# A change to a kernel

A Trainium2 kernel in Tile for eight cores. Each change is traced through the code before it is run; then its result is given, and at the end why.

## The inputs

From the reference program:

~~~python
kernel_name = 'mk_conv_attn_hybrid_d2_conv_nchw512_r4_6087c5'
~~~

The reference program's inputs, by name, type and shape, before any split over the cores:

~~~text
x: bfloat16 [32, 128, 32, 32]
L0_conv_gn_w: bfloat16 [128]
L0_conv_gn_b: bfloat16 [128]
L0_conv_qkv_w: bfloat16 [384, 128]
L0_conv_qkv_b: bfloat16 [384]
L0_conv_proj_w: bfloat16 [128, 128]
L0_conv_proj_b: bfloat16 [128]
L1_attn_in_proj_w: bfloat16 [384, 128]
L1_attn_in_proj_b: bfloat16 [384]
L1_attn_out_w: bfloat16 [128, 128]
L1_attn_out_b: bfloat16 [128]
L1_attn_ln1_g: bfloat16 [128]
L1_attn_ln1_b: bfloat16 [128]
L1_attn_w1: bfloat16 [512, 128]
L1_attn_b1: bfloat16 [512]
L1_attn_w2: bfloat16 [128, 512]
L1_attn_b2: bfloat16 [128]
L1_attn_ln2_g: bfloat16 [128]
L1_attn_ln2_b: bfloat16 [128]
L1_ffn_kernel: bfloat16 [128, 128]
L1_ffn_bias: bfloat16 [128]
L1_ffn_input_scale: bfloat16 [1]
L1_ffn_kernel_scale: bfloat16 [1]
L1_ffn_output_grad_scale: bfloat16 [1]
~~~

## The kernel

This version passes the check below.

~~~python
import numpy as np
import ml_dtypes
from concourse import mybir
import concourse.bass as bass
from concourse.libnrt import ArmIdentity, get_dma_mask_from_physical
F32 = mybir.dt.float32
BF = mybir.dt.bfloat16
U16 = mybir.dt.uint16
A = mybir.AluOpType
AF = mybir.ActivationFunctionType
ET = mybir.EngineType
AX = mybir.AxisListType
NB = 4
CH = 512
def input_shard_spec():
    return {"x": (("core_a", "core_b", "hbm"), None, None, None)}
GAP = 2
LIVE = 8
PACE = 3
def _const_arrays():
    bf = ml_dtypes.bfloat16
    ident = np.eye(128, dtype=np.float32)
    cen = ident - 1.0 / 128
    sel = np.zeros((128, 2, 32), np.float32)
    for s in range(2):
        sel[:, s, 16 * s:16 * s + 16] = 1.0 / 128
    sc = np.zeros((128, 8), np.float32)
    for g in range(8):
        sc[16 * g, g] = 1.0
    cb = np.concatenate([ident, cen, sel.reshape(128, 64), sc], axis=1).astype(bf)
    grp = np.kron(np.eye(32), np.full((4, 4), 0.25)).astype(np.float32)
    c = np.arange(128)
    me = (((c >> 4) & 1) == 0).astype(np.float32)
    cf = np.concatenate([grp, me[:, None], 1 - me[:, None]], axis=1).astype(np.float32)
    return cb, cf
class Model:
    def __init__(self):
        self.e = {"pe": 0.0, "act": 0.0, "dve": 0.0, "pool": 0.0}
        self.t = 0.0
        self.out = 0.0
        self.slots = {"G": [0.0] * 4, "S": [0.0] * 2}
        self.used = []
        self.lat = 0
    def begin(self, t):
        self.t = self.out = t
        self.used = []
    def slot(self, kind):
        q = self.slots[kind]
        f = q.pop(0)
        f = f if f < 1e11 else self.e["pe"] + 900
        q.append(1e12)
        self.e["pe"] = max(self.e["pe"], f)
        self.used.append((kind, q, len(q) - 1))
    def pe(self, cost):
        self.e["pe"] = max(self.e["pe"], self.t) + cost
    def op(self, eng, cost, after="pe"):
        t0 = max(self.t, self.e["pe"] + 170) if after == "pe" else self.out
        self.e[eng] = max(self.e[eng], t0) + cost
        self.out = max(self.out, self.e[eng] + 60)
    def fin(self, eng, cost):
        return max(self.e[eng], max(self.t, self.e["pe"] + 170)) + cost
    def end(self):
        self.out = max(self.out, self.e["pe"])
        for k, q in self.slots.items():
            for i, v in enumerate(q):
                if v == 1e12:
                    q[i] = self.out
        return self.out
def kernel(tc, ins, outs):
    nc = tc.nc
    out = outs[0]
    PS = bass.MemoryType.PSUM
    arms = {ArmIdentity(k, n=128).logical: ArmIdentity(k, n=128) for k in range(128)}
    cb_np, cf_np = _const_arrays()
    cb_d = nc.inline_tensor(cb_np, name="cst_bf")
    cf_d = nc.inline_tensor(cf_np, name="cst_f")
    M = Model()
    from contextlib import ExitStack
    with ExitStack() as es:
        P = lambda name, bufs, **k: es.enter_context(tc.tile_pool(name=name, bufs=bufs, **k))
        wp = P("wp", 1)
        big = P("big", 3)
        wk = P("wk", 2)
        sm = P("sm", 4)
        psS = P("psS", 2, space=PS)
        psG = P("psG", 4, space=PS)
        V, S, T, GP = nc.vector, nc.scalar, nc.tensor, nc.gpsimd
        def G(shape=(128, 512), dt=F32):
            M.slot("G")
            return psG.tile(list(shape), dt, tag="G", name="g")
        def GS():
            M.slot("S")
            return psS.tile([128, 2, 512], F32, tag="S", name="s")
        def mm(o, l, r, start=True, stop=True):
            n = 1
            for d in r.shape[1:]:
                n *= d
            M.pe(max(25, n * 0.515))
            T.matmul(o, l, r, start=start, stop=stop)
        def tr(o, i):
            M.pe(66)
            T.transpose(o, i, ident)
        def evac(o, p, bias=None, relu=False):
            n = 1
            for d in o.shape[1:]:
                n *= d
            ca, cd = 50 + .83 * n + (94 if bias is not None else 0), 64 + 1.04 * n + (60 if bias is not None else 0)
            if M.fin("act", ca) <= M.fin("dve", cd):
                M.op("act", ca)
                if bias is None:
                    S.copy(o, p)
                else:
                    S.activation(o, p, AF.Relu if relu else AF.Identity, bias=bias)
            else:
                M.op("dve", cd)
                if bias is None:
                    V.tensor_copy(o, p)
                elif relu:
                    V.tensor_scalar(o, p, bias, 0.0, A.add, A.max)
                else:
                    V.tensor_scalar(o, p, bias, None, A.add)
        def tt(o, a, b, op, pool_bias=0):
            fp = max(M.e["pool"], M.out) + 1110
            fd = max(M.e["dve"], M.out) + 360 + pool_bias
            if fp < fd:
                M.op("pool", 1110, "out")
                GP.tensor_tensor(o, a, b, op)
            else:
                M.op("dve", 360, "out")
                V.tensor_tensor(o, a, b, op)
        def evac_sq(z, zsq, p, bias):
            lat = M.lat
            n = 512
            d0 = M.fin("dve", 660)
            a0 = M.fin("act", 571)
            aa = M.fin("act", 1142)
            ab = max(a0, d0)
            if ab + (500 - lat) < min(max(M.e["pool"], min(a0, d0) + 60) + 1110, max(M.e["dve"], min(a0, d0) + 60) + 360 + 500 - lat):
                M.op("dve", 660)
                V.tensor_scalar(z, p, bias, None, A.add)
                M.op("act", 571)
                S.activation(zsq, p, AF.Square, bias=bias)
            else:
                evac(z, p, bias)
                tt(zsq, z, z, A.mult, 500 - lat)
        S.preload_act_table_set("natural_log_exp_and_others")
        xs = [wp.tile([128, 1024], BF, name=f"xs{b}") for b in range(NB)]
        cb = wp.tile([128, 328], BF, name="cb")
        cf = wp.tile([128, 130], F32, name="cf")
        wqkv = wp.tile([128, 3, 128], BF, name="wqkv")
        rows0 = wp.tile([32, 128], BF, name="rows0")
        rows1 = wp.tile([32, 128], BF, name="rows1")
        V.memset(rows0[:], 0.0)
        V.memset(rows1[:], 0.0)
        wpr = wp.tile([128, 128], BF, name="wpr")
        xv = [ins["x"][b].rearrange("c h w -> c (h w)") for b in range(NB)]
        nc.sync.dma_start(out=xs[0][:, 0:512], in_=xv[0][:, 0:512])
        nc.scalar.dma_start(out=xs[0][:, 512:1024], in_=xv[0][:, 512:1024])
        nc.sync.dma_start(out=wqkv[:], in_=ins["L0_conv_qkv_w"].rearrange("(t o) c -> o t c", t=3))
        nc.scalar.dma_start(out=cf[:], in_=cf_d[:])
        ri = {}
        def load_rows(tile, src, engs):
            r0 = 0
            for i, (nm, n) in enumerate(src):
                ri[nm] = r0
                engs[i % len(engs)].dma_start(out=tile[r0:r0 + n, :], in_=ins[nm].rearrange("(t c) -> t c", t=n))
                r0 += n
        load_rows(rows0, [("L0_conv_gn_w", 1), ("L0_conv_gn_b", 1), ("L0_conv_qkv_b", 3), ("L0_conv_proj_b", 1)], [nc.gpsimd])
        nc.sync.dma_start(out=cb[:], in_=cb_d[:])
        nc.scalar.dma_start(out=wpr[:], in_=ins["L0_conv_proj_w"][:, :])
        win = wp.tile([128, 3, 128], BF, name="win")
        wo = wp.tile([128, 128], BF, name="wo")
        w1 = wp.tile([128, 4, 128], BF, name="w1")
        w2 = wp.tile([128, 512], BF, name="w2")
        wf = wp.tile([128, 128], BF, name="wf")
        scb = wp.tile([128, 2], BF, name="scb")
        nc.sync.dma_start(out=win[:], in_=ins["L1_attn_in_proj_w"].rearrange("(t o) c -> o t c", t=3))
        load_rows(rows1, [("L1_attn_in_proj_b", 3), ("L1_attn_out_b", 1), ("L1_attn_ln1_g", 1), ("L1_attn_ln1_b", 1),
                          ("L1_attn_b1", 4), ("L1_attn_b2", 1), ("L1_attn_ln2_g", 1), ("L1_attn_ln2_b", 1), ("L1_ffn_bias", 1)],
                  [nc.gpsimd, nc.sync])
        nc.sync.dma_start(out=wo[:], in_=ins["L1_attn_out_w"][:, :])
        nc.sync.dma_start(out=xs[1][:], in_=xv[1])
        nc.sync.dma_start(out=w1[:], in_=ins["L1_attn_w1"].rearrange("(t o) c -> o t c", t=4))
        nc.sync.dma_start(out=w2[:], in_=ins["L1_attn_w2"][:, :])
        nc.gpsimd.dma_start(out=wf[:], in_=ins["L1_ffn_kernel"][:, :])
        nc.gpsimd.dma_start(out=scb[:, 0:1], in_=ins["L1_ffn_input_scale"].rearrange("(a b) -> a b", a=1).to_broadcast([128, 1]))
        nc.gpsimd.dma_start(out=scb[:, 1:2], in_=ins["L1_ffn_kernel_scale"].rearrange("(a b) -> a b", a=1).to_broadcast([128, 1]))
        for b in range(2, NB):
            nc.sync.dma_start(out=xs[b][:], in_=xv[b])
        ident = cb[:, 0:128]
        cen = cb[:, 128:256]
        grp = cf[:, 0:128]
        me, mo = cf[:, 128:129], cf[:, 129:130]
        def sel(s):
            return cb[:, 256 + 32 * s:288 + 32 * s]
        epsc = wp.tile([128, 1], F32, name="epsc")
        V.memset(epsc[:], 1e-5)
        sel8 = wp.tile([128, 8, 128], BF, name="sel8")
        rcall = wp.tile([128, 2 * NB, 36], F32, name="rcall")
        cols = {}
        def columns(rows, key):
            pc = G((128, 32), BF)
            T.transpose(pc[:], rows[:], cb[0:32, 0:32])
            colb = wp.tile([128, 32], BF, name="colb" + key)
            colf = wp.tile([128, 32], F32, name="colf" + key)
            V.tensor_copy(colf[:], pc[:])
            V.tensor_copy(colb[:], pc[:])
            cols[key] = (colb, colf)
        def ck(nm):
            return "0" if nm.startswith("L0") else "1"
        def cB(nm, k=0, n=1):
            return cols[ck(nm)][0][:, ri[nm] + k:ri[nm] + k + n]
        def cF(nm, k=0, n=1):
            return cols[ck(nm)][1][:, ri[nm] + k:ri[nm] + k + n]
        scale0 = 128.0 ** -0.5
        W = {}
        gnst = [None] * NB
        def gnstats(b):
            st = sm.tile([128, 12], F32, tag="st", name="st")
            V.bn_stats(st[:, 0:6], xs[b][:, 0:512])
            V.bn_stats(st[:, 6:12], xs[b][:, 512:1024])
            mv = sm.tile([128, 2], F32, tag="mv", name="mv")
            V.bn_aggr(mv[:], st[:])
            V.scalar_tensor_tensor(mv[:, 1:2], mv[:, 0:1], mv[:, 0:1], mv[:, 1:2], A.mult, A.add)
            M.op("dve", 1450, "out")
            gnst[b] = mv
        def l0weights():
            pg = G((128, 128))
            mm(pg[:], wqkv[:, 0, :], wqkv[:, 1, :])
            g0f = wp.tile([128, 128], F32, name="g0f")
            g0b = wp.tile([128, 128], BF, name="g0b")
            S.copy(g0f[:], pg[:])
            S.copy(g0b[:], pg[:])
            columns(rows0, "0")
            pt = G((128, 128), BF)
            tr(pt[:], wpr[:])
            wprT = wp.tile([128, 128], BF, name="wprT")
            V.tensor_copy(wprT[:], pt[:])
            pr = G((128, 128))
            mm(pr[:], wqkv[:, 2, :], wprT[:])
            r0f = wp.tile([128, 128], F32, name="r0f")
            r0b = wp.tile([128, 128], BF, name="r0b")
            S.copy(r0f[:], pr[:])
            S.copy(r0b[:], pr[:])
            pk = G((128, 2))
            mm(pk[:, 0:1], wqkv[:, 1, :], cB("L0_conv_qkv_b", 0))
            mm(pk[:, 1:2], wprT[:], cB("L0_conv_qkv_b", 2))
            bqk = wp.tile([128, 1], F32, name="bqk")
            c0 = wp.tile([128, 1], F32, name="c0")
            V.tensor_copy(bqk[:], pk[:, 0:1])
            V.tensor_scalar(c0[:], pk[:, 1:2], cF("L0_conv_proj_b"), None, A.add)
            W.update(g0f=g0f, g0b=g0b, r0f=r0f, r0b=r0b, bqk=bqk, c0=c0)
        gnc = [None] * NB
        gpr = [None] * NB
        vts = [None] * NB
        pts = {}
        def gn(b):
            mv = gnst[b]
            pm = G((128, 2))
            mm(pm[:], grp, mv[:])
            gm = sm.tile([128, 2], F32, tag="gm", name="gm")
            V.tensor_copy(gm[:], pm[:])
            ng = sm.tile([128, 1], F32, tag="ng", name="ng")
            V.scalar_tensor_tensor(ng[:], gm[:, 0:1], gm[:, 0:1], gm[:, 1:2], A.mult, A.subtract)
            M.op("dve", 200)
            rl = sm.tile([128, 1], F32, tag="rl", name="rl")
            S.activation(rl[:], ng[:], AF.Ln, bias=epsc[:], scale=-1.0)
            S.activation(rl[:], rl[:], AF.Exp, scale=-0.5)
            M.op("act", 340, "out")
            L = sm.tile([128, 128], BF, tag="L", name="L")
            V.tensor_scalar(L[:], W["g0f"][:], rl[:], cF("L0_conv_gn_w"), A.mult, A.mult)
            a = sm.tile([128, 1], F32, tag="a", name="a")
            V.tensor_scalar(a[:], rl[:], cF("L0_conv_gn_w"), None, A.mult)
            R = sm.tile([128, 128], BF, tag="R", name="R")
            V.tensor_scalar(R[:], W["r0f"][:], a[:], None, A.mult)
            bb = sm.tile([128, 1], F32, tag="bb", name="bb")
            V.tensor_scalar(bb[:], gm[:, 0:1], a[:], -1.0, A.mult, A.mult)
            bbb = sm.tile([128, 1], BF, tag="bbb", name="bbb")
            V.tensor_scalar(bbb[:], bb[:], cF("L0_conv_gn_b"), None, A.add)
            asc = sm.tile([128, 1], F32, tag="asc", name="asc")
            V.tensor_scalar(asc[:], a[:], scale0, None, A.mult)
            M.op("dve", 800, "out")
            yield
            g = big.tile([128, 1024], BF, tag="gp", name="gp")
            ps = [G(), G()]
            pb = G((128, 2))
            mm(ps[0][:], L[:], xs[b][:, 0:512])
            mm(pb[:, 0:1], W["g0b"][:], bbb[:])
            mm(pb[:, 1:2], W["r0b"][:], bbb[:])
            mm(ps[1][:], L[:], xs[b][:, 512:1024])
            be = sm.tile([128, 1], F32, tag="be", name="be")
            V.tensor_scalar(be[:], pb[:, 0:1], W["bqk"][:], asc[:], A.add, A.mult)
            M.op("dve", 150)
            V.tensor_scalar(g[:, 0:512], ps[0][:], asc[:], be[:], A.mult, A.add)
            M.op("dve", 660)
            S.activation(g[:, 512:1024], ps[1][:], AF.Identity, bias=be[:], scale=asc[:])
            M.op("act", 660)
            c1 = sm.tile([128, 1], F32, tag="c1", name="c1")
            V.tensor_scalar(c1[:], pb[:, 1:2], W["c0"][:], None, A.add)
            M.op("dve", 130)
            gnc[b] = c1
            gpr[b] = g
            yield
            vt = big.tile([128, 8, 129], BF, tag="vt", name="vt")
            GP.memset(vt[:, :, 128:129], 1.0)
            for h in range(2):
                p = G()
                for j in range(4):
                    m = h * 4 + j
                    mm(p[:, j * 128:(j + 1) * 128], xs[b][:, m * 128:(m + 1) * 128], R[:])
                evac(vt[:, h * 4:(h + 1) * 4, 0:128], p[:].rearrange("p (j c) -> p j c", j=4))
                if h == 0:
                    yield
            vts[b] = vt
        def score0(b, c):
            PT = big.tile([128, 8, 512], BF, tag="PT", name="PT", bufs=3)
            pts[b, c] = PT
            for m in range(0, 8, 2):
                p = GS()
                for h in range(2):
                    mm(p[:, h, :], xs[b][:, (m + h) * 128:(m + h + 1) * 128], gpr[b][:, c * 512:(c + 1) * 512])
                S.activation(PT[:, m:m + 2, :], p[:], AF.Exp)
                M.op("act", 904)
                yield "S" if m < 6 else "G"
        def prep():
            GP.tensor_copy(sel8[:], cb[:, 320:328].unsqueeze(2).to_broadcast([128, 8, 128]))
            M.op("pool", 1000, "out")
            columns(rows1, "1")
            pw = G((128, 384), BF)
            for t in range(3):
                tr(pw[:, t * 128:(t + 1) * 128], win[:, t, :])
            winT = wp.tile([128, 384], BF, name="winT")
            evac(winT[:], pw[:])
            yield
            pw = G((128, 384))
            mm(pw[:], cen, winT[:])
            wq = wp.tile([128, 128], BF, name="wq")
            V.tensor_scalar(wq[:], pw[:, 0:128], 0.25, None, A.mult)
            wkv = wp.tile([128, 256], BF, name="wkv")
            evac(wkv[:], pw[:, 128:384])
            bq = wp.tile([128, 1], F32, name="bq")
            V.tensor_scalar(bq[:], cF("L1_attn_in_proj_b", 0), 0.25, None, A.mult)
            M.op("dve", 300, "out")
            yield
            pw = G((128, 512), BF)
            for t in range(4):
                tr(pw[:, t * 128:(t + 1) * 128], w1[:, t, :])
            w1T = wp.tile([128, 512], BF, name="w1T")
            evac(w1T[:], pw[:])
            pw = G((128, 128))
            mm(pw[:], wo[:], cen)
            cwo = wp.tile([128, 128], BF, name="cwo")
            evac(cwo[:], pw[:])
            yield
            w1g = wp.tile([128, 512], BF, name="w1g")
            V.tensor_scalar(w1g[:], w1T[:], cF("L1_attn_ln1_g"), None, A.mult)
            pw = G((128, 4))
            for t in range(4):
                mm(pw[:, t:t + 1], w1T[:, t * 128:(t + 1) * 128], cB("L1_attn_ln1_b"))
            b1e = wp.tile([128, 4], F32, name="b1e")
            V.tensor_tensor(b1e[:], pw[:], cF("L1_attn_b1", 0, 4), A.add)
            tmp = sm.tile([128, 1], BF, tag="tmpb", name="tmpb")
            V.tensor_scalar(tmp[:], cF("L1_attn_b2"), cF("L1_attn_ln1_b"), None, A.add)
            pw = G((128, 4))
            mm(pw[:, 0:1], cen, cB("L1_attn_out_b"), True, False)
            mm(pw[:, 0:1], cwo[:], cB("L1_attn_in_proj_b", 2), False, True)
            mm(pw[:, 1:2], cen, tmp[:])
            mm(pw[:, 2:3], cen, cB("L1_attn_ln2_b"))
            cz = wp.tile([128, 3], F32, name="cz")
            V.tensor_copy(cz[:], pw[:, 0:3])
            M.op("dve", 600)
            yield
            pw = G()
            for t in range(4):
                mm(pw[:, t * 128:(t + 1) * 128], w2[:, t * 128:(t + 1) * 128], cen)
            cw2 = wp.tile([128, 512], BF, name="cw2")
            evac(cw2[:], pw[:])
            cg1 = wp.tile([128, 128], BF, name="cg1")
            V.tensor_scalar(cg1[:], cen, cF("L1_attn_ln1_g"), None, A.mult)
            bfin = wp.tile([128, 1], F32, name="bfin")
            V.tensor_scalar(bfin[:], cF("L1_ffn_bias"), cF("L1_attn_ln2_b"), None, A.add)
            M.op("dve", 300)
            yield
            sc = wp.tile([128, 2], F32, name="sc")
            V.tensor_copy(sc[:], scb[:])
            s2 = wp.tile([128, 2], F32, name="s2")
            V.tensor_tensor(s2[:, 0:1], sc[:, 0:1], sc[:, 0:1], A.mult)
            V.tensor_scalar(s2[:, 1:2], s2[:, 0:1], 1e-5, None, A.mult)
            sin = wp.tile([128, 1], F32, name="sin")
            V.scalar_tensor_tensor(sin[:], sc[:, 0:1], -1.0, sc[:, 0:1], A.mult, A.max)
            isk = wp.tile([128, 1], F32, name="isk")
            V.reciprocal(isk[:], sc[:, 1:2])
            ky = wp.tile([128, 128], BF, name="ky")
            V.tensor_scalar(ky[:], wf[:], isk[:], None, A.mult)
            kq = wp.tile([128, 128], BF, name="kq")
            quant(kq[:], ky[:], [128, 128])
            kqs = wp.tile([128, 128], BF, name="kqs")
            V.tensor_scalar(kqs[:], kq[:], sin[:], sc[:, 1:2], A.mult, A.mult)
            M.op("dve", 1000, "out")
            W.update(wq=wq, wk=wkv[:, 0:128], wv=wkv[:, 128:256], bq=bq, cwo=cwo, cz=cz, w1g=w1g, b1e=b1e,
                     cw2=cw2, cg1=cg1, g2=cF("L1_attn_ln2_g"), bfin=bfin, s2=s2, kq=kqs)
        def quant(o, y, shape):
            E = wk.tile(shape, BF, tag="qE" + str(shape[1]), name="qE")
            V.tensor_scalar(E[:].bitcast(U16), y.bitcast(U16), 0x7F80, None, A.bitwise_and)
            V.tensor_scalar(E[:], E[:], 2.0 ** -6, 24.0, A.max, A.mult)
            M.op("dve", 410, "out")
            w_ = wk.tile(shape, BF, tag="qw" + str(shape[1]), name="qw")
            tt(w_[:], y, E[:], A.add, 300 - M.lat)
            tt(w_[:], w_[:], E[:], A.subtract, 300 - M.lat)
            V.tensor_scalar(o, w_[:], 448.0, -448.0, A.min, A.max)
            M.op("dve", 205, "out")
        def ln_apply(o, z, zsq, eps=None, scl=1.0, g=None):
            pv = G((128, 64))
            for s in range(2):
                for j in range(4):
                    c = j * 128 + s * 64
                    M.pe(10)
                    T.matmul(pv[32 * j:32 * j + 32, :], sel(s), zsq[:, c:c + 64], start=s == 0, stop=s == 1)
            rs = sm.tile([128, 64], F32, tag="rs", name="rs")
            S.activation(rs[:], pv[:], AF.Ln, bias=epsc[:] if eps is None else eps, scale=scl)
            M.op("act", 200)
            rb = sm.tile([128, 64], BF, tag="rb", name="rb")
            S.activation(rb[:], rs[:], AF.Exp, scale=-0.5)
            M.op("act", 105, "out")
            yield
            pbc = G()
            for q in range(8):
                mm(pbc[:, q * 64:(q + 1) * 64], sel8[:, q, :], rb[:])
            if g is None:
                V.tensor_tensor(o, pbc[:], z, A.mult)
            else:
                V.scalar_tensor_tensor(o, pbc[:], g, z, A.mult, A.mult)
            M.op("dve", 605)
            yield
        def av0(b, c, On, rc0):
            for h in range(2):
                p = G((128, 2, 129))
                for jj in range(2):
                    n = h * 2 + jj
                    for m in range(8):
                        mm(p[:, jj, :], pts[b, c][:, m, n * 128:(n + 1) * 128], vts[b][:, m, :], m == 0, m == 7)
                rc = rc0[:, h * 2:h * 2 + 2].unsqueeze(2)
                V.reciprocal(rc, p[:, :, 128:129])
                V.tensor_tensor(On[:, h * 2:h * 2 + 2, :], p[:, :, 0:128], rc.to_broadcast([128, 2, 128]), A.mult)
                M.op("dve", 420)
                yield
        osb = [wp.tile([128, 1024], BF, name=f"osb{b}") for b in range(NB)]
        v1s = [wp.tile([128, 4, 8, 17], BF, name=f"v1_{i}") for i in range(4)]
        for v1 in v1s:
            GP.memset(v1[:, :, :, 16:17], 1.0)
        def stageC(b, c):
            tk = slice(c * CH, (c + 1) * CH)
            c1 = gnc[b]
            rc0 = rcall[:, b * 2 + c, :]
            yield from score0(b, c)
            On = wk.tile([128, 4, 128], BF, tag="On", name="On")
            yield from av0(b, c, On, rc0)
            t = wk.tile([128, CH], BF, tag="t", name="t", bufs=LIVE)
            p = G()
            on_pe = M.e["dve"] - M.e["act"] > 500
            if on_pe:
                mm(p[:], ident, xs[b][:, tk], True, False)
            for j in range(4):
                mm(p[:, j * 128:(j + 1) * 128], On[:, j, :], ident, j == 0 and not on_pe, j == 3)
            if on_pe:
                S.activation(t[:], p[:], AF.Identity, bias=c1[:])
                M.op("act", 571)
            else:
                V.scalar_tensor_tensor(t[:], p[:], c1[:], xs[b][:, tk], A.add, A.add)
                M.op("dve", 660)
            yield
            p = G()
            mm(p[:], cen, t[:])
            zsq = wk.tile([128, CH], BF, tag="zsq1", name="zsq")
            S.activation(zsq[:], p[:], AF.Square)
            M.op("act", 478)
            u = wk.tile([128, CH], BF, tag="u", name="u", bufs=4)
            yield
            yield from ln_apply(u[:], t[:], zsq)
            q = wk.tile([128, CH], BF, tag="q", name="q")
            p = G()
            mm(p[:], W["wq"][:], u[:])
            evac(q[:], p[:], W["bq"][:])
            k = wk.tile([128, CH], BF, tag="k", name="k")
            p = G()
            mm(p[:], W["wk"], u[:])
            evac(k[:], p[:])
            q2 = wk.tile([128, 2, CH], BF, tag="q2", name="q2")
            V.tensor_scalar(q2[:, 0, :], q[:], me, None, A.mult)
            V.tensor_scalar(q2[:, 1, :], q[:], mo, None, A.mult)
            M.op("dve", 460, "out")
            yield
            v1 = v1s[(b * 2 + c) % 4]
            p = G()
            for j in range(4):
                mm(p[:, j * 128:(j + 1) * 128], u[:, j * 128:(j + 1) * 128], W["wv"])
            evac(v1[:, :, :, 0:16], p[:].rearrange("p (b h d) -> p b h d", b=4, h=8))
            yield "S"
            pe = wk.tile([128, 4, 256], BF, tag="pe", name="pe")
            for rp in range(2):
                p = GS()
                for bl in range(4):
                    for w in range(4):
                        for rr in range(2):
                            r = rp * 2 + rr
                            t0 = bl * 128 + w * 32
                            M.pe(8)
                            T.matmul(p[32 * w:32 * w + 32, rr, bl * 64:bl * 64 + 64].rearrange("p (j q) -> p j q", j=2),
                                     k[32 * r:32 * r + 32, t0:t0 + 32], q2[32 * r:32 * r + 32, :, t0:t0 + 32],
                                     start=True, stop=True)
                S.activation(pe[:, rp * 2:rp * 2 + 2, :], p[:, :, 0:256], AF.Exp)
                M.op("act", 480)
                yield "S"
            at = wk.tile([128, 4, 128], BF, tag="at", name="at")
            for wpi in range(2):
                p = GS()
                for h in range(8):
                    for bl in range(4):
                        for ww in range(2):
                            w = wpi * 2 + ww
                            q0 = bl * 64 + (h % 2) * 32
                            M.pe(5)
                            T.matmul(p[32 * bl:32 * bl + 32, ww, h * 17:h * 17 + 17],
                                     pe[32 * w:32 * w + 32, h // 2, q0:q0 + 32],
                                     v1[32 * w:32 * w + 32, bl, h, :], start=True, stop=True)
                pv = p[:, :, 0:136].rearrange("p w (h d) -> p w h d", h=8)
                rc = rc0[:, 4 + 16 * wpi:20 + 16 * wpi].rearrange("p (w h) -> p w h", w=2).unsqueeze(3)
                V.reciprocal(rc, pv[:, :, :, 16:17])
                V.tensor_tensor(at[:, wpi * 2:wpi * 2 + 2, :].rearrange("p w (h d) -> p w h d", h=8),
                                pv[:, :, :, 0:16], rc.to_broadcast([128, 2, 8, 16]), A.mult)
                M.op("dve", 505)
                yield "S" if wpi == 0 else "G"
            p = G((128, 4, 128), BF)
            for w in range(4):
                tr(p[:, w, :], at[:, w, :])
            aT = wk.tile([128, CH], BF, tag="aT", name="aT")
            V.tensor_copy(aT[:].rearrange("p (b w q) -> p w b q", b=4, w=4), p[:].rearrange("p w (b q) -> p w b q", b=4))
            M.op("dve", 335)
            yield
            p = G()
            mm(p[:], cen, u[:], True, False)
            mm(p[:], W["cwo"][:], aT[:], False, True)
            z = wk.tile([128, CH], BF, tag="z2", name="z")
            zsq = wk.tile([128, CH], BF, tag="zsq2", name="zsq")
            evac_sq(z[:], zsq[:], p[:], W["cz"][:, 0:1])
            xh = wk.tile([128, CH], BF, tag="xh", name="xh", bufs=3)
            yield
            yield from ln_apply(xh[:], z[:], zsq)
            hh = wk.tile([128, 4, CH], BF, tag="hh", name="hh")
            for f in range(4):
                p = G()
                mm(p[:], W["w1g"][:, f * 128:(f + 1) * 128], xh[:])
                evac(hh[:, f, :], p[:], W["b1e"][:, f:f + 1], True)
                if f % 2:
                    yield
            p = G()
            mm(p[:], W["cg1"][:], xh[:], True, False)
            for f in range(4):
                mm(p[:], W["cw2"][:, f * 128:(f + 1) * 128], hh[:, f, :], False, f == 3)
            z = wk.tile([128, CH], BF, tag="z3", name="z")
            zsq = wk.tile([128, CH], BF, tag="zsq3", name="zsq")
            evac_sq(z[:], zsq[:], p[:], W["cz"][:, 1:2])
            y2 = wk.tile([128, CH], BF, tag="y2", name="y2")
            yield
            yield from ln_apply(y2[:], z[:], zsq, g=W["g2"])
            t2 = wk.tile([128, CH], BF, tag="t2", name="t2", bufs=3)
            M.begin(M.t)
            tt(t2[:], y2[:], t[:], A.add, 500 - M.lat)
            yield
            p = G()
            mm(p[:], cen, t2[:])
            z = wk.tile([128, CH], BF, tag="z4", name="z")
            zsq = wk.tile([128, CH], BF, tag="zsq4", name="zsq")
            evac_sq(z[:], zsq[:], p[:], W["cz"][:, 2:3])
            y = wk.tile([128, CH], BF, tag="y", name="y")
            yield
            yield from ln_apply(y[:], z[:], zsq, eps=W["s2"][:, 1:2], scl=W["s2"][:, 0:1])
            yq = wk.tile([128, CH], BF, tag="yq", name="yq")
            M.begin(M.t)
            quant(yq[:], y[:], [128, CH])
            yield
            p = G()
            mm(p[:], W["kq"][:], yq[:])
            V.scalar_tensor_tensor(osb[b][:, tk], p[:], W["bfin"][:], t2[:], A.add, A.add)
            M.op("dve", 660)
        recv = [nc.dram_tensor(f"recv{b}", [7, 128, 1024], BF) for b in range(NB - 1)]
        recv_s = wp.tile([128, 7, 1024], BF, name="recv_s")
        def rv(b, q, lo, hi):
            return recv[b][q - 1, :, lo:hi] if b < NB - 1 else recv_s[:, q - 1, lo:hi]
        pieces = [(b, 0, 1024) for b in range(NB - 1)] + [(NB - 1, 0, 512), (NB - 1, 512, 1024)]
        with tc.collective(replica_groups=[list(range(8))], shared_outs=[r[:] for r in recv] + [recv_s[:]], sems=len(pieces)) as cc:
            def send(i):
                b, lo, hi = pieces[i]
                for arm in tc.SwitchCoreId([ET.Pool, ET.SP], n=128):
                    r = arm.logical % 8
                    if r:
                        dst = arms[arm.logical - r]
                        cc.remote_dma(rv(b, r, lo, hi), osb[b][:, lo:hi], remote_sem=cc.sems[i], pid=dst.pa.pnc,
                                      routing_id=arm.pa.rid, dma_engine_mask=get_dma_mask_from_physical(arm.pa.phys, dst.pa.phys))
                    else:
                        if i == 0:
                            cc.wait_entry_barrier(synchronizes=[])
                        n = sum(bin(get_dma_mask_from_physical(arms[arm.logical + q].pa.phys, arm.pa.phys)).count("1") for q in range(1, 8))
                        ov = lambda q: out[4 * q + b].rearrange("c h w -> c (h w)")[:, lo:hi]
                        nc.sync.dma_start(out=ov(0), in_=osb[b][:, lo:hi])
                        cc.wait_inc(cc.sems[i], n, acquire=[recv[b][:]] if b < NB - 1 else [recv_s[:, :, lo:hi]])
                        for q in range(1, 8):
                            nc.sync.dma_start(out=ov(q), in_=rv(b, q, lo, hi))
            class Job:
                def __init__(self, kind, b, c, gen, kind0="G"):
                    self.kind, self.b, self.c, self.gen = kind, b, c, gen
                    self.ready, self.idx, self.need = 0.0, 0, kind0
            sent = 0
            fin = set()
            def step(j):
                nonlocal sent
                M.begin(j.ready)
                try:
                    j.need = next(j.gen) or "G"
                    j.idx += 1
                    j.ready = M.end()
                    return True
                except StopIteration:
                    M.end()
                    j.idx = 10 ** 6
                    if j.kind == "C":
                        fin.add((j.b, j.c))
                        while sent < len(pieces):
                            b, lo, hi = pieces[sent]
                            if all((b, x) in fin for x in range(lo // 512, hi // 512)):
                                send(sent)
                                sent += 1
                            else:
                                break
                    return False
            M.begin(0.0)
            gnstats(0)
            l0weights()
            M.end()
            g0 = Job("N", 0, 0, gn(0))
            while step(g0):
                pass
            cj = [Job("C", b, c, stageC(b, c), "S") for b in range(NB) for c in range(2)]
            for j in cj:
                j.ready = M.e["pe"]
            pj = Job("P", 0, 0, prep())
            pj.ready = M.e["pe"]
            gj = {b: Job("N", b, 0, gn(b)) for b in range(1, NB)}
            nxt_stats = 1
            gdone = {0}
            pdone = False
            while any(j.idx < 10 ** 6 for j in cj):
                cand = []
                nlive = sum(0 < j.idx < 10 ** 6 for j in cj)
                for i, j in enumerate(cj):
                    if j.idx >= 10 ** 6:
                        continue
                    if j.b not in gdone:
                        continue
                    if j.idx == 0 and (nlive >= LIVE or (i >= 3 and cj[i - 3].idx < 6)):
                        continue
                    if i and cj[i - 1].idx < j.idx + GAP:
                        continue
                    if j.idx >= 8 and not pdone:
                        continue
                    cand.append((i * PACE + j.idx, j))
                for b, j in gj.items():
                    if j.idx < 10 ** 6 and b - 1 in gdone and cj[2 * b - 2].idx >= 1:
                        cand.append((2 * b * PACE - 3 + j.idx, j))
                if not pdone and cj[0].idx >= 1:
                    cand.append((2 + j.idx, pj))
                def start(j):
                    return max(j.ready, M.e["pe"], M.slots[j.need][0])
                s0 = min(start(j) for _, j in cand)
                pri, j = min((x for x in cand if start(x[1]) <= s0 + 150), key=lambda x: x[0])
                if j.kind == "N" and j.idx == 0:
                    M.begin(M.e["pe"])
                    gnstats(j.b)
                    j.ready = M.out
                M.lat = 0 if cj[-1].idx < 9 else 500
                alive = step(j)
                if not alive and j.kind == "N":
                    gdone.add(j.b)
                if not alive and j.kind == "P":
                    pdone = True
~~~

## The check

Each version is built for the chip and then run in the instruction-level simulator with its race detector on. The run must end, and the outputs must be finite and agree with the reference within bounds. A version can fail by a data race, a semaphore race, a deadlock, NaN or inf, wrong values, a read of memory that it has not written, or a refusal by the build. The simulator fills memory that was never written with NaN and refuses most reads of bytes that still belong to an earlier tile. Tile gives a tile its slot at its first write; tiles of one tag take their slots in the order in which the code first writes them, while other ready work may be reordered; a deadlock over slots is found when the kernel is built.

## Change 1, to the kernel above

~~~diff
--- before.py
+++ after.py
@@ -1,3 +1,4 @@
+import copy
 import numpy as np
 import ml_dtypes
 from concourse import mybir
@@ -6,6 +7,7 @@
 F32 = mybir.dt.float32
 BF = mybir.dt.bfloat16
 U16 = mybir.dt.uint16
+I32 = mybir.dt.int32
 A = mybir.AluOpType
 AF = mybir.ActivationFunctionType
 ET = mybir.EngineType
@@ -17,6 +19,9 @@
 GAP = 2
 LIVE = 8
 PACE = 3
+GUARD_LAST = True
+RC_MAX = 1e25
+RC_MIN = 1e-25
 def _const_arrays():
     bf = ml_dtypes.bfloat16
     ident = np.eye(128, dtype=np.float32)
@@ -79,9 +84,21 @@
     with ExitStack() as es:
         P = lambda name, bufs, **k: es.enter_context(tc.tile_pool(name=name, bufs=bufs, **k))
         wp = P("wp", 1)
-        big = P("big", 3)
-        wk = P("wk", 2)
-        sm = P("sm", 4)
+        bigp = P("big", 3)
+        sl = P("sl", 1)
+        class Sel:
+            def __init__(self, pool):
+                self.pool = pool
+            def tile(self, shape, dt, tag, name, **k):
+                if not safe[0]:
+                    return self.pool.tile(shape, dt, tag=tag, name=name, **k)
+                tag = {"zsq1": "zsq", "zsq2": "zsq", "zsq3": "zsq", "zsq4": "zsq", "z2": "z", "z3": "z", "z4": "z",
+                       "At": "z", "q": "z", "aT": "zsq", "y": "z", "qE512": "zsq"}.get(tag, tag)
+                return sl.tile(shape, dt, tag="s" + tag, name="s" + name)
+        safe = [False]
+        big = Sel(bigp)
+        wk = Sel(P("wk", 2))
+        sm = Sel(P("sm", 4))
         psS = P("psS", 2, space=PS)
         psG = P("psG", 4, space=PS)
         V, S, T, GP = nc.vector, nc.scalar, nc.tensor, nc.gpsimd
@@ -122,7 +139,7 @@
         def tt(o, a, b, op, pool_bias=0):
             fp = max(M.e["pool"], M.out) + 1110
             fd = max(M.e["dve"], M.out) + 360 + pool_bias
-            if fp < fd:
+            if fp < fd and not safe[0]:
                 M.op("pool", 1110, "out")
                 GP.tensor_tensor(o, a, b, op)
             else:
@@ -135,7 +152,7 @@
             a0 = M.fin("act", 571)
             aa = M.fin("act", 1142)
             ab = max(a0, d0)
-            if ab + (500 - lat) < min(max(M.e["pool"], min(a0, d0) + 60) + 1110, max(M.e["dve"], min(a0, d0) + 60) + 360 + 500 - lat):
+            if safe[0] or ab + (500 - lat) < min(max(M.e["pool"], min(a0, d0) + 60) + 1110, max(M.e["dve"], min(a0, d0) + 60) + 360 + 500 - lat):
                 M.op("dve", 660)
                 V.tensor_scalar(z, p, bias, None, A.add)
                 M.op("act", 571)
@@ -193,6 +210,8 @@
         me, mo = cf[:, 128:129], cf[:, 129:130]
         def sel(s):
             return cb[:, 256 + 32 * s:288 + 32 * s]
+        ones = wp.tile([128, 1], BF, name="ones")
+        V.memset(ones[:], 1.0)
         epsc = wp.tile([128, 1], F32, name="epsc")
         V.memset(epsc[:], 1e-5)
         sel8 = wp.tile([128, 8, 128], BF, name="sel8")
@@ -302,7 +321,7 @@
             gpr[b] = g
             yield
             vt = big.tile([128, 8, 129], BF, tag="vt", name="vt")
-            GP.memset(vt[:, :, 128:129], 1.0)
+            (V if safe[0] else GP).memset(vt[:, :, 128:129], 1.0)
             for h in range(2):
                 p = G()
                 for j in range(4):
@@ -315,6 +334,22 @@
         def score0(b, c):
             PT = big.tile([128, 8, 512], BF, tag="PT", name="PT", bufs=3)
             pts[b, c] = PT
+            if safe[0]:
+                for n in range(4):
+                    n0 = c * 512 + n * 128
+                    p = GS()
+                    for h in range(2):
+                        mm(p[:, h, :], gpr[b][:, n0:n0 + 128], xs[b][:, h * 512:(h + 1) * 512])
+                    mx = sm.tile([128, 1], F32, tag="mx0", name="mx0")
+                    V.tensor_reduce(mx[:], p[:], op=A.max, axis=AX.XY)
+                    V.tensor_scalar(mx[:], mx[:], -1.0, None, A.mult)
+                    Pn = wk.tile([128, 1024], BF, tag="Pn", name="Pn")
+                    S.activation(Pn[:].rearrange("p (h m) -> p h m", h=2), p[:], AF.Exp, bias=mx[:])
+                    p = G((128, 8, 128), BF)
+                    for m in range(8):
+                        tr(p[:, m, :], Pn[:, m * 128:(m + 1) * 128])
+                    V.tensor_copy(PT[:, :, n * 128:(n + 1) * 128], p[:])
+                return
             for m in range(0, 8, 2):
                 p = GS()
                 for h in range(2):
@@ -490,14 +525,38 @@
             V.tensor_scalar(q2[:, 1, :], q[:], mo, None, A.mult)
             M.op("dve", 460, "out")
             yield
-            v1 = v1s[(b * 2 + c) % 4]
+            if safe[0]:
+                v1 = wk.tile([128, 4, 8, 17], BF, tag="v1", name="v1")
+                V.memset(v1[:, :, :, 16:17], 1.0)
+            else:
+                v1 = v1s[(b * 2 + c) % 4]
             p = G()
             for j in range(4):
                 mm(p[:, j * 128:(j + 1) * 128], u[:, j * 128:(j + 1) * 128], W["wv"])
             evac(v1[:, :, :, 0:16], p[:].rearrange("p (b h d) -> p b h d", b=4, h=8))
             yield "S"
             pe = wk.tile([128, 4, 256], BF, tag="pe", name="pe")
-            for rp in range(2):
+            if safe[0]:
+                for rp in range(2):
+                    p = GS()
+                    for bl in range(4):
+                        for w in range(4):
+                            for rr in range(2):
+                                r = rp * 2 + rr
+                                t0 = bl * 128 + w * 32
+                                for j in range(2):
+                                    c0_ = bl * 64 + j * 32
+                                    T.matmul(p[32 * w:32 * w + 32, rr, c0_:c0_ + 32], q2[32 * r:32 * r + 32, j, t0:t0 + 32],
+                                             k[32 * r:32 * r + 32, t0:t0 + 32], start=True, stop=True)
+                    sv = p[:, :, 0:256].rearrange("p r (g k) -> p r g k", g=8)
+                    mx = sm.tile([128, 2, 8, 1], F32, tag="mx1", name="mx1")
+                    V.tensor_reduce(mx[:, :, :, 0], sv, op=A.max, axis=AX.X)
+                    d = wk.tile([128, 2, 8, 32], F32, tag="sd", name="sd")
+                    V.tensor_tensor(d[:], sv, mx[:].to_broadcast([128, 2, 8, 32]), A.subtract)
+                    eb = wk.tile([128, 2, 256], BF, tag="eb", name="eb")
+                    S.activation(eb[:], d[:].rearrange("p r g k -> p r (g k)"), AF.Exp)
+                    V.transpose(pe[:, rp * 2:rp * 2 + 2, :], eb[:])
+            for rp in range(0 if safe[0] else 2):
                 p = GS()
                 for bl in range(4):
                     for w in range(4):
@@ -606,6 +665,37 @@
                         cc.wait_inc(cc.sems[i], n, acquire=[recv[b][:]] if b < NB - 1 else [recv_s[:, :, lo:hi]])
                         for q in range(1, 8):
                             nc.sync.dma_start(out=ov(q), in_=rv(b, q, lo, hi))
+            flags = {}
+            def flag(b):
+                r = rcall[:, 2 * b:2 * b + 2, :]
+                f = sm.tile([128, 2], F32, tag="fl", name="fl")
+                V.tensor_reduce(f[:, 0:1], r, op=A.max, axis=AX.XY)
+                V.tensor_reduce(f[:, 1:2], r, op=A.min, axis=AX.XY)
+                V.tensor_scalar(f[:, 0:1], f[:, 0:1], RC_MAX, None, A.is_gt)
+                V.tensor_scalar(f[:, 1:2], f[:, 1:2], RC_MIN, None, A.is_lt)
+                fb = sm.tile([128, 1], BF, tag="fb", name="fb")
+                V.tensor_tensor(fb[:], f[:, 0:1], f[:, 1:2], A.max)
+                M.op("dve", 700, "out")
+                p = G((1, 1))
+                mm(p[:], fb[:], ones[:])
+                fi = wp.tile([1, 1], I32, name=f"fi{b}")
+                V.tensor_copy(fi[:], p[:])
+                M.op("dve", 70)
+                flags[b] = fi
+            def guard(b):
+                keep = (copy.deepcopy(M.__dict__), gnst[b], gnc[b], gpr[b], vts[b])
+                bad = nc.values_load(flags[b][0:1, 0:1], engines=[ET.PE, ET.Activation, ET.DVE], min_val=0, max_val=128)
+                with tc.If(bad > 0):
+                    safe[0] = True
+                    gnstats(b)
+                    for _ in gn(b):
+                        pass
+                    for c in range(2):
+                        for _ in stageC(b, c):
+                            pass
+                    safe[0] = False
+                M.__dict__.update(keep[0])
+                gnst[b], gnc[b], gpr[b], vts[b] = keep[1:]
             class Job:
                 def __init__(self, kind, b, c, gen, kind0="G"):
                     self.kind, self.b, self.c, self.gen = kind, b, c, gen
@@ -627,7 +717,9 @@
                         fin.add((j.b, j.c))
                         while sent < len(pieces):
                             b, lo, hi = pieces[sent]
-                            if all((b, x) in fin for x in range(lo // 512, hi // 512)):
+                            if all((b, x) in fin for x in range(2 if GUARD_LAST else hi // 512)):
+                                if lo == 0:
+                                    guard(b)
                                 send(sent)
                                 sent += 1
                             else:
@@ -679,6 +771,10 @@
                     j.ready = M.out
                 M.lat = 0 if cj[-1].idx < 9 else 500
                 alive = step(j)
+                if j.kind == "C" and j.b not in flags and all(cj[2 * j.b + x].idx >= 16 for x in range(2)):
+                    M.begin(j.ready)
+                    flag(j.b)
+                    M.end()
                 if not alive and j.kind == "N":
                     gdone.add(j.b)
                 if not alive and j.kind == "P":
~~~

### Trace

1. Diff in order.
 - Imports `copy`; adds `I32`, `GUARD_LAST`, `RC_MAX`, `RC_MIN`.
 - New pool `sl` with one buffer; class `Sel` wraps `big`, `wk`, `sm` and, under `safe[0]`, renames tags and allocates from `sl`.
 - `tt` and `evac_sq`: the safe branch keeps off GpSimd.
 - New `ones` [128,1].
 - `gn`: `vt` memset goes to V when safe.
 - `score0`: safe branch with max subtraction, exp, PE transposes into `PT`.
 - `stageC`: own `v1`, and safe scores transposed into `pe`.
 - `flag(b)`: reduces `rcall`, matmul to [1,1], int `fi{b}`.
 - `guard(b)`: `values_load`, `tc.If`, reruns batch b.
 - Send condition waits for both halves; the scheduler loop calls `flag`.

2. SBUF space, since a second set of buffers appears. Per partition, small tiles rounded to 32 bytes: `wp` 52,960 (`recv_s` 14,336, `osb` 8,192, `xs` 8,192, `v1s` 4,352, weights and small tiles the rest); `big` 6,144 + 6,240 + 24,576 = 36,960; `wk` 70,656; `sm` about 5,504; `sl` about 40,384 (`PT` 8,192, `hh` 4,096, the other tiles once each). Total 206,464 against about 208 KiB. It fits by about 6.4 KiB.

3. Flag path. `rcall[:, 2b:2b+2, :]` has 36 columns per half: 0–3 from `av0`, 4–35 from the two `wpi` trips (4+16·0..20, 20..36). Is every column written before `flag`? It runs once both jobs have idx >= 16. Trips: `score0` yields 4, `av0` 2, the `t` block 1 (7), `zsq` 1 (8), `ln_apply` 2 (10), q/k 1 (11), v1 1 (12), pe 2 (14), at 2 (16). At idx 16 both reciprocals are traced. This closes. `fb` and `ones` are bf16 [128,1], the product is at most 128, and VectorE converts the PSUM value to int32 in SBUF.

4. Does `guard(b)` find `flags[b]`? It runs when both halves are finished; idx becomes 10**6 there, but `flag` was already called at 16, before the end. With `lo == 0` only, batch 3 is guarded once, for its first piece, and both halves are required by `range(2 ...)`. This closes.

5. Engines inside the If: loaded on PE, Activation, DVE. Safe mode diverts `tt` to V, `vt` memset to V, `evac_sq` to V and ACT; `evac` uses only those two. No GpSimd or DMA instruction remains in `gn` or `stageC`. `M` is restored from the deep copy afterwards.

6. Safe local scores. Output `p[32w:32w+32, rr, ...]` from operands at partitions 32r with r = rp*2+rr. `p` is [128,2,512] F32, so `rr` picks a 2 KiB bank: row tile r writes bank rr alone. The product gives queries on partitions, keys on columns; `V.transpose` of 32×32 blocks gives keys on partitions at column bl*64+j*32+query, matching what the original form wrote and the later matmul reads. `d` in F32 takes one PSUM input. This closes.

7. Safe `score0`: `gpr` as lhsT gives queries on partitions; the row max is over both banks (`XY`); 8 transposes fill [128,8,128] bf16 = 2,048 bytes, one bank; the copy puts keys on partitions in `PT[:, :, n*128...]`. Same layout as the normal branch.

8. Tag merging with one slot per tag. `sl = P("sl", 1)`, and `Sel.tile` passes neither `bufs` nor a second slot: `return sl.tile(shape, dt, tag="s" + tag, name="s" + name)`. Tag "sz" serves `q`, `z2`, `z3`, `z4`, `y`; tag "szsq" serves `zsq1`..`zsq4`, `aT`, `qE512`. Is each earlier tile finished before the next is first written?
 - `q`: read by the two `q2` writes, then `z2` is written much later. Fine.
 - `z2`: its last read is `V.tensor_tensor(o, pbc[:], z, A.mult)` with o = `xh`, own tag. Fine.
 - `z3`: read with o = `y2`, own tag. Fine.
 - `zsq1`: read by the `ln_apply` matmuls before `aT`. `aT` is read by the `cwo` matmul, whose PSUM result feeds `zsq2`. Fine.
 - `zsq4` is read by the `pv` matmuls before `qE512` in `quant`. Fine.

9. Another pair: `z4` then `y`. The code is `z = wk.tile([128, CH], BF, tag="z4", ...)`, `y = wk.tile([128, CH], BF, tag="y", ...)`, `yield from ln_apply(y[:], z[:], zsq, eps=..., scl=...)`. With `g is None`, the first write of `y` is `V.tensor_tensor(o, pbc[:], z, A.mult)`, o = `y`, z = `z4`. That one instruction reads `z4` and first-writes `y`.

10. Can `y` get its slot? Both map to "sz" with one buffer. `y` needs the slot at this instruction; the slot becomes free when `z4` is released, and the release depends on all of `z4`'s accessors, this instruction among them. The instruction waits for a release that waits for the instruction. No other slot exists, and reordering other ready work cannot help. In the normal branch `z4` and `y` have separate tags with two slots, so it never arises there. The body is traced at build whatever the flag's runtime value, since `tc.If` schedules both ways, so data that never raise the flag do not avoid it.

11. The other single-slot pairs: `u` is written from `t` (tags "su" and "st"); `sm`'s `st` becomes "sst", so no clash; `t2` reads `y2` and `t`, all distinct; `qw512` is updated in place within one tile; `PT`, `On`, `hh` in the c = 1 rerun wait for c = 0 readers that are already traced. Only `y` over `z4` closes a loop.

12. Weighing. Space, engines, layouts and flag order hold. The slot cycle on "sz" is certain on every schedule and is met when the kernel is built, before any data matter. The forecast is a deadlock over slots.

Verdict before the run: it deadlocks (chance of passing: 7 in 100).

### Result

The version deadlocked.

~~~text
concourse.bass_interp.DeadlockException: Deadlock detected!
Tile s_3960 (needed by I-3961, InstMatmult from kernel.py::116) is waiting for a slot of tag 'S' of pool 'psS' (bufs=2); all of that tag's slots are held by s_3924, s_3942.
Tile smx0_3945 (needed by I-3946, InstTensorReduce from kernel.py::344) is waiting for a slot of tag 'smx0' (without tag= or offset=, a tile's tag is its name) of pool 'sl' (bufs=1); all of that tag's slots are held by smx0_3927.
Tile sPn_3930 (needed by I-3931, InstActivation from kernel.py::347) is waiting for a slot of tag 'sPn' (without tag= or offset=, a tile's tag is its name) of pool 'sl' (bufs=1); all of that tag's slots are held by sPn_3912.
Tile sy_3870 (needed by I-3893, InstTensorTensor from kernel.py::465) is waiting for a slot of tag 'sz' of pool 'sl' (bufs=1); all of that tag's slots are held by sz_3866.
If the tiles on a line above must be live at the same time, raise bufs= for their tag or give some of them another tag.
Core 0, ins I-3896, InstTensorScalarPtr from kernel.py::439 deadlocked waiting for instruction I-3893, InstTensorTensor from kernel.py::465 to complete in instruction I-3896
Core 0, ins I-3897, InstTensorScalarPtr from kernel.py::440 deadlocked waiting for instruction I-3896, InstTensorScalarPtr from kernel.py::439 to complete in instruction I-3897
Core 0, ins I-3899, InstTensorTensor from kernel.py::147 deadlocked waiting for instruction I-3893, InstTensorTensor from kernel.py::465 to complete in instruction I-3899
Core 0, ins I-3899, InstTensorTensor from kernel.py::147 deadlocked waiting for instruction I-3897, InstTensorScalarPtr from kernel.py::440 to complete in instruction I-3899
Core 0, ins I-3900, InstTensorTensor from kernel.py::147 deadlocked waiting for instruction I-3899, InstTensorTensor from kernel.py::147 to complete in instruction I-3900
[cut]
~~~

## Trying a fix

Steps 9 and 10 found it: in the message `sy_3870` waits for the one `sz` slot, held by `sz_3866`, at I-3893, line 465, the multiply in `ln_apply`. Giving `y` its own tag lets that instruction read `z4` while writing `y`.

~~~diff
--- before.py
+++ after.py
@@ -94,5 +94,5 @@
                     return self.pool.tile(shape, dt, tag=tag, name=name, **k)
                 tag = {"zsq1": "zsq", "zsq2": "zsq", "zsq3": "zsq", "zsq4": "zsq", "z2": "z", "z3": "z", "z4": "z",
-                       "At": "z", "q": "z", "aT": "zsq", "y": "z", "qE512": "zsq"}.get(tag, tag)
+                       "At": "z", "q": "z", "aT": "zsq", "qE512": "zsq"}.get(tag, tag)
                 return sl.tile(shape, dt, tag="s" + tag, name="s" + name)
         safe = [False]
~~~

`y` now uses tag "sy", which no other tile has, so its write no longer needs the slot it reads. `qE512` over `zsq4` stays safe, since `y` depends on the matmuls that read `zsq4`. The tile adds 1,024 bytes: 207,488 of about 208 KiB. The waits on `psS`, `smx0` and `sPn` should clear as followers. What remains is a fault behind the deadlock, in the If, the flag load or the sends. Chance of passing: 84 in 100.

The patched version passed the check.

The run confirms that the slot cycle was the only fault the check found, and that the waits on `psS`, `smx0` and `sPn` cleared with it. It does not show that the body of the If ran; nor was the patched version run on a chip. The patch cures the fault and costs 1,024 bytes. Mapping `"y"` to `"k"`, whose readers are done by then, looks open too, but is untested.

## Why change 1 failed

By Tile's rule a tile takes its slot at its first write, and an earlier tile of the tag frees it only after the last of all its accessors. One instruction cannot be both over a single slot. Before the change, the same multiply was safe because `z4` and `y` had separate tags in `wk`, with two slots each. `tc.If` gives no shelter: its body is scheduled whatever the flag holds.

On a chip. The build stops while the instructions are being ordered, so no program exists and nothing reaches a chip.

The trace in hindsight. The forecast was right, and steps 9 and 10 decided it.

Step 2 holds: adding the safe tiles with 32-byte rounding gives 40,384 for `sl`, with `Pn` and `sd` counted at 2,048 each. The total is 206,464, which leaves about 6,400 bytes of about 208 KiB. The patched version, with one more 1,024-byte tag, leaves about 5,300 and builds.

Steps 8 and 11 hold for the other merged pairs, since no second slot cycle appeared. The pass does not say whether the flag ever rose, so it leaves the safe layouts of steps 6 and 7 resting on the trace.

To carry over. When tiles are merged onto a tag of a one-buffer pool, check for each pair that every use of the earlier tile can finish before the first write of the later one. An instruction that reads the earlier tile while making that write breaks this, as does a use of the earlier tile that depends on that write. Look inside helpers such as `ln_apply` too, and inside branches taken only at run time.
